# Graph network layer: normalise, gather, sum by target, convolve, scatter rows

A Trainium2 kernel in raw Bass, and a series of changes to it. Each change is traced through the code, then its result is given.

The kernel runs every node row through a dense path in 98 blocks, 49 of them in phase 0 and 49 beside the edges in phase 1, and carries 25088 padded edges through phases 1 to 5 in 49 batches of four 128-row tiles. `batches` gives each engine the same sequence of batch number, parity and per-parity count, partly unrolled and partly in a `Fori` loop. GpSimd gathers and scatters rows by index, the Tensor engine sums messages by target and applies the weights in PSUM, the Scalar engine copies PSUM out, squares, applies Relu and takes roots, the Vector engine does most of the remaining arithmetic, and sync moves rows to and from DRAM tables. Buffers such as `msg`, `sums`, `new_row` and `st_src` have two halves chosen by parity. Semaphores, most with per-batch counts, order all of it, and `Links` orders consecutive Vector instructions that depend on each other.

## The inputs

The reference program's inputs, by name, type and shape:

~~~text
x: float32 [100000, 64]
src: int32 [25000]
dst: int32 [25000]
edge_weight: float32 [25000]
L2_gnn_W1: float32 [128, 128]
L2_gnn_b1: float32 [128]
L2_gnn_W2: float32 [128, 64]
L2_gnn_b2: float32 [64]
L3_gnn_W1: float32 [64, 64]
L3_gnn_b1: float32 [64]
L3_gnn_W2: float32 [64, 64]
L3_gnn_b2: float32 [64]
~~~

## The kernel

This version passes the check below. Parts that the changes do not touch are left out, as marked.

~~~python
from contextlib import ExitStack
import concourse.bass as bass
import concourse.mybir as mybir
from concourse.alu_op_type import AluOpType as ALU
F32, I32, U8 = mybir.dt.float32, mybir.dt.int32, mybir.dt.uint8
ACT = mybir.ActivationFunctionType
AX = mybir.AxisListType
P = 128
D = 64
EPS = 1e-5
N = 100000
E = 25000
TB = 4
E_PAD = -(-E // (P * TB)) * P * TB
TILES = E_PAD // P
BATCHES = TILES // TB
PAD_DST = N + 96
MAP_ROWS = N + 352
FAR = 1 << 20
RW = 2 * P
RR = E_PAD // RW
G = 8
BLOCK = P * G
BLOCKS = -(-N // BLOCK)
def bc(ap, *shape):
    return ap.unsqueeze(len(ap.shape)).broadcast_to(list(shape))
def batches(eng, body):
    for b in range(3):
        body(b, b % 2, b // 2)
    with eng.Fori(0, (BATCHES - 5) // 2) as r:
        body(r * 2 + 3, 1, r + 1)
        body(r * 2 + 4, 0, r + 2)
    for b in range(BATCHES - 2, BATCHES):
        body(b, b % 2, b // 2)
def wait(eng, met, sem, value):
    if not isinstance(value, int):
        value = eng.snap(value)
        eng.wait_ge(*met)
    eng.wait_ge(sem, value)
class Links:
    def __init__(self, sem, per):
        self.sem, self.per = sem, per
    def begin(self, eng, n):
        self.eng, self.n, self.k = eng, n, 0
    def __call__(self, instruction):
        self.k += 1
        instruction.then_inc(self.sem, 1)
        self.eng.wait_ge(self.sem, self.n * self.per + self.k)
    def end(self):
        assert self.k == self.per, (self.k, self.per)
class Norm:
# ... lines 52 to 64 left out
    LINKS_A, LINKS_C = 2, 1
    def dve_centre(self, nc, link, y):
        link(nc.vector.tensor_reduce(self.mean[:, :], y, AX.X, ALU.add))
        link(nc.vector.tensor_scalar(self.mean_d[:, :], self.mean[:, :], 1.0 / D, None, ALU.mult))
        nc.vector.tensor_tensor(self.centred[:, :, :], y, bc(self.mean_d[:, :], P, self.g, D),
                                ALU.subtract).then_inc(self.s_centred, 1)
    def act_square(self, nc, act, n):
        act.wait_ge(self.s_centred, n + 1)
        nc.scalar.activation(self.square[:, :, :], self.centred[:, :, :], ACT.Square).then_inc(self.s_square, 1)
    def dve_total(self, nc, dve, n):
        dve.wait_ge(self.s_square, n + 1)
        nc.vector.tensor_reduce(self.total[:, :], self.square[:, :, :], AX.X, ALU.add).then_inc(self.s_total, 1)
    def act_root(self, nc, act, n, eps):
        act.wait_ge(self.s_total, n + 1)
        nc.scalar.activation(self.root[:, :], self.total[:, :], ACT.Sqrt, bias=eps,
                             scale=self.scale).then_inc(self.s_root, 1)
    def dve_scale(self, nc, dve, n, link, out):
        dve.wait_ge(self.s_root, n + 1)
        link(nc.vector.reciprocal(self.inverse[:, :], self.root[:, :]))
        return nc.vector.tensor_tensor(out, self.centred[:, :, :], bc(self.inverse[:, :], P, self.g, D), ALU.mult)
def build(nc, x, src, dst, edge_weight, w_21, b_21, w_22, b_22, w_31, b_31, w_32, b_32, out):
    ctx = ExitStack()
    with ctx:
        def sb(name, shape, dt):
            return ctx.enter_context(nc.sbuf_tensor(name, shape, dt))
        def sem(name):
            return ctx.enter_context(nc.semaphore(name))
        slot_map = nc.dram_tensor("slot_map", [MAP_ROWS, 1], I32, kind="Internal").ap()
        dst_dram = nc.dram_tensor("dst_dram", [E_PAD], F32, kind="Internal").ap()
        table = [None] + [nc.dram_tensor(f"table{k}", [2 * E_PAD, D], F32, kind="Internal").ap() for k in (1, 2, 3, 4)]
# ... lines 95 to 156 left out
        psum = [ctx.enter_context(nc.psum_tensor(f"ps{k}", [P, 512], F32)) for k in range(8)]
        DA, DB, DC, DD, EA, EB, EC, ED = psum
# ... lines 159 to 163 left out
        class Rows:
            def __init__(self, name, g, banks, hid=None):
                self.g, self.name = g, name
                self.n0 = Norm(sb, sem, f"{name}0", g, (1.0 + EPS) / D)
# ... lines 168 to 178 left out
            def y(self):
                return self.res[:, 0:self.g * D].rearrange("p (g d) -> p g d", d=D)
# ... lines 181 to 192 left out
            def act_hidden(self, act, n):
                act.wait_ge(self.s_hidp, n + 1)
                for h in range(2):
                    last = nc.scalar.activation(self.hid[:, h, :], self.hid_ps[h], ACT.Relu, bias=hid_bias[:, :])
                last.then_inc(self.s_hid, 1)
# ... lines 198 to 206 left out
            def act_copy(self, act, n, to, ready, done):
                act.wait_ge(ready, n + 1)
                nc.scalar.activation(to, self.turn[:, 0:self.g * D], ACT.Copy).then_inc(done, 1)
            def pe_conv1(self, pe, n):
                pe.wait_ge(self.s_x3t, n + 1)
                nc.tensor.matmul(self.hid_ps[0], w_conv[0][:, :], self.x2t[:, :], start=True,
                                 stop=True).then_inc(self.s_h1p, 1)
            def act_conv1(self, act, n):
                act.wait_ge(self.s_h1p, n + 1)
                nc.scalar.activation(self.h1[:, :], self.hid_ps[0], ACT.Relu, bias=conv_bias_col[:, :]).then_inc(self.s_h1, 1)
        dense = Rows("dense", G, (DA, [DB[:, :], DC[:, :]], DD))
        dense.n2 = Norm(sb, sem, "dense2", G, like=dense.n0)
        x_in = sb("x_in", [P, 2, G, D], F32)
        x_out = sb("x_out", [P, 2, G, D], F32)
        s_xin = [sem("s_xin0"), sem("s_xin1")]
        s_xout = sem("s_xout")
        s_stored = [sem("s_stored0"), sem("s_stored1")]
        link_d = Links(sem("s_link_d"), 3 * 3 + 2)
        s_dadd = sem("s_dadd")
        srows = Rows("srows", TB, (EA[:, 0:TB * D], [EC[:, 0:TB * D], ED[:, 0:TB * D]], EA[:, TB * D:2 * TB * D]), hid[:, :, 0:TB * D])
        src_x1 = sb("src_x1", [P, TB, D], F32)
        src_root = sb("src_root", [P, TB], F32)
        src_inv = sb("src_inv", [P, TB], F32)
        src_h1 = sb("src_h1", [P, TB, D], F32)
        s_root1 = sem("s_root1")
        s_x1s = sem("s_x1s")
        s_h1t = sem("s_h1t")
        s_h1o = sem("s_h1o")
        s_sst = [sem(f"s_sst{k}") for k in range(4)]
        link_s = Links(sem("s_link_s"), 2 * 3 + 2)
        s_stage = sem("s_stage")
        s_row = [sem("s_row0"), sem("s_row1")]
        s_row3 = [sem("s_row3_0"), sem("s_row3_1")]
        s_mask = sem("s_mask")
        s_scat = [sem("s_scat0"), sem("s_scat1")]
        s_msgin = [sem("s_msgin0"), sem("s_msgin1")]
        s_dstin = [sem("s_dstin0"), sem("s_dstin1")]
        s_slotin = [sem("s_slotin0"), sem("s_slotin1")]
        s_msg = sem("s_msg")
        s_same = sem("s_same")
# ... lines 247 to 262 left out
        NORM = {1: 0, 2: 1, 3: 2, 5: 3}
        def before(ph):
            return (ph - 1) * BATCHES
        def before_par(ph, par):
            return (ph - 1) * ((BATCHES + 1 - par) // 2)
        def norms(ph, n):
            return n + NORM[ph] * BATCHES
        x_blocks = x[0:(BLOCKS - 1) * BLOCK, :].rearrange("(b p g) d -> b p g d", p=P, g=G)
        out_blocks = out[0:(BLOCKS - 1) * BLOCK, :].rearrange("(b p g) d -> b p g d", p=P, g=G)
        def dense_rows(blocks, whole, b):
            if isinstance(b, int) and b == BLOCKS - 1:
                return whole[N - BLOCK:N, :].rearrange("(p g) d -> p g d", g=G)
            return blocks[b]
        def table_rows(k, b, half):
            t = table[k][half * E_PAD:(half + 1) * E_PAD, :].rearrange("(b j p) d -> b p j d", j=TB, p=P)
            return t[b]
        block = ctx.enter_context(nc.Block())
        @block.sync
        def _(sp):
# ... lines 282 to 293 left out
            sp.wait_ge(s_rows, 1)
            sp.dma_start(dst_dram.rearrange("(r c) -> r c", c=RW), rows_f[:, 1, :]).then_inc(s_dstd, 16)
            sp.wait_ge(s_dstd, 16)
            dst_rows = dst_dram.rearrange("(b a c) -> b a c", a=1, c=TB * P)
            def dense_io(b, par, k, first=False):
                if not first:
                    if not isinstance(b, int) or b >= 2:
                        wait(sp, (s_dstd, 16), dense.n0.s_centred, b - 1)
                sp.dma_start(x_in[:, par, :, :], dense_rows(x_blocks, x, b)).then_inc(s_xin[par], 16)
                if not first:
                    wait(sp, (s_dstd, 16), s_xout, b)
                    sp.dma_start(dense_rows(out_blocks, out, b - 1), x_out[:, 1 - par, :, :]).then_inc(s_stored[1 - par], 16)
            def phase0(i, par, k):
                if not isinstance(i, int) or i >= 2:
                    wait(sp, (s_dstd, 16), s_mask, i - 1)
                sp.dma_start(dst_row[:, par, :], dst_rows[i].broadcast_to([P, TB * P])).then_inc(s_row[par], 16)
                dense_io(i, par, k, first=isinstance(i, int) and i == 0)
            batches(sp, phase0)
            def phase1(i, par, k):
                dense_io(i + BATCHES, 1 - par, None)
                wait(sp, (s_dstd, 16), s_x1s, i + 1)
                sp.dma_start(table_rows(1, i, 1), src_x1[:, :, :]).then_inc(s_sst[0], 16)
                wait(sp, (s_dstd, 16), srows.s_x2, i + 1)
                sp.dma_start(table_rows(2, i, 1), srows.x2[:, :, :]).then_inc(s_sst[1], 16)
                wait(sp, (s_dstd, 16), srows.s_x3, i + 1)
                sp.dma_start(table_rows(3, i, 1), srows.x3[:, :, :]).then_inc(s_sst[2], 16)
                wait(sp, (s_dstd, 16), s_h1o, i + 1)
                sp.dma_start(table_rows(4, i, 1), src_h1[:, :, :]).then_inc(s_sst[3], 16)
                wait(sp, (s_dstd, 16), s_new, i + 1 + before(1))
                sp.dma_start(table_rows(1, i, 0), new_row[:, par, :, :]).then_inc(s_put[par], 16)
            batches(sp, phase1)
            last = BLOCKS - 1
            sp.wait_ge(s_xout, last + 1)
            sp.wait_ge(s_stored[(last - 1) % 2], 16 * (BLOCKS // 2))
            sp.dma_start(dense_rows(out_blocks, out, last), x_out[:, last % 2, :, :]).then_inc(s_stored[last % 2], 16)
            for ph in (2, 3, 4):
                def phase(i, par, k, ph=ph):
                    if ph == 3:
                        if not isinstance(i, int) or i >= 2:
                            wait(sp, (s_dstd, 16), s_tailf, i - 1)
                        sp.dma_start(dst_row[:, par, :], dst_rows[i].broadcast_to([P, TB * P])).then_inc(s_row3[par], 16)
                    wait(sp, (s_dstd, 16), s_new, i + 1 + before(ph))
                    sp.dma_start(table_rows(ph, i, 0), new_row[:, par, :, :]).then_inc(s_put[par], 16)
                batches(sp, phase)
            def phase5(i, par, k):
                if not isinstance(i, int) or i >= 2:
                    wait(sp, (s_dstd, 16), s_agg[1], i - 1)
                if isinstance(i, int) and i == 0:
                    sp.wait_ge(s_put[0], 16 * before_par(5, 0))
                    sp.wait_ge(s_put[1], 16 * before_par(5, 1))
                sp.dma_start(own_row[:, par, :, :], table_rows(4, i, 0)).then_inc(s_ownin[par], 16)
            batches(sp, phase5)
        @block.gpsimd
        def _(pool):
            nc.gpsimd.memset(far_map[:, :], FAR)
            nc.gpsimd.memset(src_r[:, :], 0)
# ... lines 350 to 359 left out
            nc.gpsimd.affine_select(out=ident[:, :], in_=ident[:, :], compare_op=ALU.not_equal, fill=1.0, base=0,
                                    pattern=[[-1, P]], channel_multiplier=1).then_inc(s_psel, 1)
            for h in range(2):
                pool.dma_start(w_self[64 * h:64 * h + 64, :], w_21[0:D, :]).then_inc(s_load_w, 16)
# ... lines 364 to 370 left out
            for to, b in ((out_bias, b_22), (conv_bias[0], b_31), (conv_bias[1], b_32)):
                for g in range(G):
                    pool.dma_start(to[0:1, g, :], b.rearrange("(a d) -> a d", a=1)).then_inc(s_load_w, 16)
            nc.gpsimd.iota(slot_i[:, :], pattern=[[P, TILES]], base=0, channel_multiplier=1).then_inc(s_psel, 1)
            nc.gpsimd.iota(own_i[:, :], pattern=[[P, TILES]], base=E_PAD, channel_multiplier=1).then_inc(s_psel, 1)
            pool.wait_ge(s_cols, 1)
            nc.gpsimd.affine_select(out=prev_f[:, :], in_=prev_f[:, :], compare_op=ALU.is_ge, fill=-1.0, base=-(P - 1),
                                    pattern=[[0, TILES]], channel_multiplier=1).then_inc(s_psel, 1)
            nc.gpsimd.affine_select(out=tail_key[:, :], in_=tail_key[:, :], compare_op=ALU.is_equal, fill=-1.0, base=0,
                                    pattern=[[1, RR], [0, 2]], channel_multiplier=-1).then_inc(s_psel, 1)
            pool.wait_ge(s_psel, 5)
            pool.wait_ge(s_map0, 16)
            def stage(pieces):
                for to, frm in pieces:
                    last = nc.gpsimd.tensor_copy(to, frm)
                last.then_inc(s_stage, 1)
                pool.wait_ge(s_stage, 1)
            def cols_of(t, i):
                return t[:, bass.ts(i, TB)]
            def phase0(i, par, k):
                pool.sem_clear(s_stage)
                if not isinstance(i, int) or i >= 2:
                    wait(pool, (s_psel, 5), s_scat[par], 16 * TB * k)
                stage([(st_src[:, par, :], cols_of(scat_i, i)), (st_val[:, par, :], cols_of(slot_i, i))])
                for j in range(TB):
                    pool.indirect_dma_start(out=slot_map, out_offset=bass.IndirectOffsetOnAxis(ap=st_src[:, par, j:j + 1], axis=0),
                                            in_=st_val[:, par, j:j + 1], in_offset=None,
                                            bounds_check=MAP_ROWS - 1, oob_is_err=False).then_inc(s_scat[par], 16)
            batches(pool, phase0)
            pool.wait_ge(s_scat[0], 16 * TB * ((BATCHES + 1) // 2))
            pool.wait_ge(s_scat[1], 16 * TB * (BATCHES // 2))
            def gather(to, rows, idx, done):
                return pool.indirect_dma_start(out=to, out_offset=None, in_=rows,
                                               in_offset=bass.IndirectOffsetOnAxis(ap=idx, axis=0)).then_inc(done, 16)
            def phase1(i, par, k):
                pool.sem_clear(s_stage)
                if not isinstance(i, int) or i >= 2:
                    wait(pool, (s_psel, 5), s_new, i - 1 + before(1))
                stage([(st_src[:, par, :], cols_of(src_i, i)), (st_dst[:, par, :], cols_of(dst_i, i))])
                for j in range(TB):
                    gather(msg[:, par, j, 0:D], x, st_src[:, par, j:j + 1], s_msgin[par])
                for j in range(TB):
                    gather(x_dst[:, par, j, :], x, st_dst[:, par, j:j + 1], s_dstin[par])
                for j in range(TB):
                    gather(got_slot[:, par, j:j + 1], slot_map, st_src[:, par, j:j + 1], s_slotin[par])
            batches(pool, phase1)
            for h in range(2):
                gather(tail_slot[:, h:h + 1], slot_map, key_i[:, h:h + 1], s_tails)
            for ph in (2, 3, 4, 5):
                pool.wait_ge(s_put[0], 16 * before_par(ph, 0))
                pool.wait_ge(s_put[1], 16 * before_par(ph, 1))
                pool.wait_ge(s_sst[ph - 2], 16 * BATCHES)
                if ph == 2:
                    pool.wait_ge(s_look, BATCHES)
                if ph == 3:
                    pool.wait_ge(s_tails, 32)
                    for h in range(2):
                        pool.indirect_dma_start(out=tail[0:RR, h, 0:D], out_offset=None, in_=table[2],
                                                in_offset=bass.IndirectOffsetOnAxis(ap=tail_slot[:, h:h + 1], axis=0),
                                                bounds_check=2 * E_PAD - 1, oob_is_err=False).then_inc(s_tailr, 16)
                if ph == 5:
                    pool.wait_ge(s_stored[0], 16 * (BLOCKS // 2))
                    pool.wait_ge(s_stored[1], 16 * (BLOCKS // 2))
                def phase(i, par, k, ph=ph):
                    pool.sem_clear(s_stage)
                    to = pair[:, par, :, 0:D] if ph == 3 else msg[:, par, :, 0:D]
                    if not isinstance(i, int) or i >= 2:
                        wait(pool, (s_psel, 5), s_new, i - 1 + before(ph))
                    stage([(st_src[:, par, :], cols_of(look_i, i))])
                    for j in range(TB):
                        gather(to[:, j, :], table[ph - 1], st_src[:, par, j:j + 1], s_msgin[par])
                    if ph == 5 and not (isinstance(i, int) and i == 0):
                        scatter(i - 1, 1 - par, k if par == 1 else k - 1)
                def scatter(i, par, k):
                    pool.sem_clear(s_stage)
                    if not isinstance(i, int) or i >= 2:
                        wait(pool, (s_psel, 5), s_scattered[par], 16 * TB * k)
                    wait(pool, (s_psel, 5), s_new, i + 1 + before(5))
                    stage([(st_dst[:, par, :], cols_of(scat_i, i))])
                    for j in range(TB):
                        pool.indirect_dma_start(out=out, out_offset=bass.IndirectOffsetOnAxis(ap=st_dst[:, par, j:j + 1], axis=0),
                                                in_=new_row[:, par, j, :], in_offset=None,
                                                bounds_check=N - 1, oob_is_err=False).then_inc(s_scattered[par], 16)
                batches(pool, phase)
            scatter(BATCHES - 1, (BATCHES - 1) % 2, (BATCHES - 1) // 2)
            pool.wait_ge(s_scattered[0], 16 * TB * ((BATCHES + 1) // 2))
            pool.wait_ge(s_scattered[1], 16 * TB * (BATCHES // 2))
        @block.scalar
        def _(act):
            act.wait_ge(s_prep, 1)
            def dense_head(b):
                dense.n0.act_square(nc, act, b)
                dense.n0.act_root(nc, act, b, eps_x2[:, :])
            def rows_mid(c, n):
                c.act_copy(act, n, c.x2t[:, :], c.s_turn, c.s_x2t)
                c.act_hidden(act, n)
            def rows_low(c, n):
                c.act_copy(act, n, c.x2t[:, :], c.s_turn3, c.s_x3t)
                c.act_conv1(act, n)
            def norm(m, n, e):
                m.act_square(nc, act, n)
                m.act_root(nc, act, n, e)
# ... lines 473 to 479 left out
            def expand(ph, i):
                if ph > 1 or not isinstance(i, int) or i >= 1:
                    act.wait_ge(s_sum, TB * i + TB * before(ph))
                nc.scalar.activation(same_f[:, :, :], same8[:, bass.ts(i, TB), :], ACT.Copy)
                nc.scalar.activation(carry_f[:, :, :], carry8[:, bass.ts(i, TB), :], ACT.Copy).then_inc(s_same, 1)
            def take_sums(ph, i, par):
                for j in range(TB):
                    act.wait_ge(s_sum, TB * i + j + 1 + TB * before(ph))
                    nc.scalar.activation(sums[:, par, j, :], sums_ps[:, j, 0:D + 2], ACT.Copy).then_inc(s_sums, 1)
            def phase0(i, par, k):
                dense_block(i)
            batches(act, phase0)
            act.wait_ge(s_mask, BATCHES)
            def phase1(i, par, k):
                b = i + BATCHES
                expand(1, i)
                norm(dense.n0, b, eps_x2[:, :])
                srows.n0.act_square(nc, act, i)
                srows.n0.act_root(nc, act, i, eps_x2[:, :])
                nc.scalar.activation(src_root[:, :], srows.n0.total[:, :], ACT.Sqrt, bias=eps_x1[:, :],
                                     scale=1.0 / D).then_inc(s_root1, 1)
                rows_mid(dense, b)
                take_sums(1, i, par)
                rows_mid(srows, i)
                norm(dense.n1, b, eps[:, :])
                norm(srows.n1, i, eps[:, :])
                norm(en, norms(1, i), eps[:, :])
                rows_low(dense, b)
                rows_low(srows, i)
                act.wait_ge(s_h1t, i + 1)
                if not isinstance(i, int) or i >= 1:
                    act.wait_ge(s_sst[3], 16 * i)
                nc.scalar.activation(src_h1[:, :, :], EA[:, 0:TB * D].rearrange("p (j d) -> p j d", d=D), ACT.Copy).then_inc(s_h1o, 1)
                norm(dense.n2, b, eps[:, :])
            batches(act, phase1)
            def phase2(i, par, k):
                expand(2, i)
                take_sums(2, i, par)
                norm(en, norms(2, i), eps[:, :])
# ... lines 519 to 521 left out
            def phase3(i, par, k):
# ... lines 523 to 526 left out
                nc.scalar.activation(hid[:, 0, :], EC[:, :], ACT.Relu, bias=hid_bias[:, :])
                nc.scalar.activation(hid[:, 1, :], ED[:, :], ACT.Relu, bias=hid_bias[:, :]).then_inc(s_hide, 1)
                act.wait_ge(s_mp, i + 1)
                nc.scalar.activation(msg[:, par, :, 0:D], EA[:, 0:TB * D].rearrange("p (j d) -> p j d", d=D), ACT.Copy).then_inc(s_msg, 1)
                take_sums(3, i, par)
                norm(en, norms(3, i), eps[:, :])
            batches(act, phase3)
            for ph in (4, 5):
                def phase(i, par, k, ph=ph):
                    expand(ph, i)
                    take_sums(ph, i, par)
                    act.wait_ge(s_aggt[ph - 4], i + 1)
                    nc.scalar.activation(feat[:, 0:TB * D], EA[:, 0:TB * D], ACT.Copy).then_inc(s_aggc[ph - 4], 1)
                    if ph == 5:
                        norm(en, norms(5, i), eps[:, :])
                batches(act, phase)
        @block.tensor
        def _(pe):
            pe.wait_ge(s_psel, 1)
            pe.wait_ge(s_rows, 1)
            for q, r in enumerate((1, 0, 3, 4)):
# ... lines 548 to 552 left out
            def rows_mid(c, n):
                c.pe_turn(pe, n, c.x2, c.s_x2, c.s_turn)
                c.pe_hidden(pe, n)
                c.pe_out(pe, n)
            def rows_low(c, n):
                c.pe_turn(pe, n, c.x3, c.s_x3, c.s_turn3)
                c.pe_conv1(pe, n)
            def dense_conv2(n):
                pe.wait_ge(dense.s_h1, n + 1)
                nc.tensor.matmul(DD[:, :], one_row[:, :], conv_bias[1][:, :, :].rearrange("p g d -> p (g d)"), start=True, stop=True)
                for q in range(G // 2):
                    last = nc.tensor.matmul(DD[:, q * P:(q + 1) * P], dense.h1[:, q * P:(q + 1) * P], w_conv[1][:, :],
                                            start=False, stop=True, skip_group_check=True)
                last.then_inc(dense.s_h2, 1)
            def sum_by_target(ph, i, par, width, message_ready):
                pe.wait_ge(s_same, i + 1 + before(ph))
                message_ready()
                if ph > 1 or not isinstance(i, int) or i >= 1:
                    pe.wait_ge(s_sums, TB * i + TB * before(ph))
                for j in range(TB):
                    nc.tensor.matmul(sums_ps[:, j, 0:width], same_f[:, j, :], msg[:, par, j, 0:width], start=j == 0, stop=True,
                                     skip_group_check=True)
                for j in range(TB):
                    carried = sums[:, par, j - 1, 0:width] if j else sums[:, 1 - par, TB - 1, 0:width]
                    if j:
                        pe.wait_ge(s_sums, TB * i + j + TB * before(ph))
                    nc.tensor.matmul(sums_ps[:, j, 0:width], carry_f[:, j, :], carried, start=False, stop=True,
                                     skip_group_check=True).then_inc(s_sum, 1)
            def phase0(i, par, k):
                rows_mid(dense, i)
                rows_low(dense, i)
                dense_conv2(i)
            batches(pe, phase0)
            def phase1(i, par, k):
                b = i + BATCHES
                rows_mid(dense, b)
                sum_by_target(1, i, par, D + 2, lambda: pe.wait_ge(s_msgin[par], 16 * TB * (k + 1 + before_par(1, par))))
                rows_mid(srows, i)
                rows_low(dense, b)
                rows_low(srows, i)
                pe.wait_ge(srows.s_h1, i + 1)
                for q in range(TB // 2):
                    last = nc.tensor.transpose(EA[:, q * P:(q + 1) * P], srows.h1[:, q * P:(q + 1) * P], ident[:, :])
                last.then_inc(s_h1t, 1)
                dense_conv2(b)
            batches(pe, phase1)
            def phase2(i, par, k):
                sum_by_target(2, i, par, D + 2, lambda: pe.wait_ge(s_msg, i + 1 + 0))
            batches(pe, phase2)
            pe.wait_ge(s_tailr, 32)
            def phase3(i, par, k):
                pe.wait_ge(s_tailf, i + 1)
                for j in range(TB):
                    last = nc.tensor.matmul(EA[:, j * P:j * P + D + 2], tail_f[:, j, :], tail[:, j % 2, :], start=True, stop=True)
                last.then_inc(s_tailp, 1)
                pe.wait_ge(s_pair, i + 1)
                for j in range(TB):
                    last = nc.tensor.transpose(EB[:, j * P:(j + 1) * P], pair[:, par, j, :], ident[:, :])
                last.then_inc(s_pairt, 1)
                pe.wait_ge(s_feat, i + 1)
                nc.tensor.matmul(EC[:, :], w_src_dst[:, :], feat[:, :], start=True, stop=True)
                nc.tensor.matmul(ED[:, :], w_self[D:2 * D, :], feat[D:2 * D, :], start=True, stop=True).then_inc(s_hidp, 1)
                pe.wait_ge(s_hide, i + 1)
                nc.tensor.matmul(EA[:, :], one_row[:, :], out_bias[:, :, :].rearrange("p g d -> p (g d)"), start=True, stop=True)
                for h in range(2):
                    for j in range(TB):
                        last = nc.tensor.matmul(EA[:, (h * TB + j) * D:(h * TB + j + 1) * D], hid[:, h, j * P:(j + 1) * P], w_out[:, :],
                                                start=False, stop=True, skip_group_check=True)
                last.then_inc(s_mp, 1)
                sum_by_target(3, i, par, D + 2, lambda: pe.wait_ge(s_msg, i + 1 + BATCHES))
            batches(pe, phase3)
            for ph in (4, 5):
                def phase(i, par, k, ph=ph):
                    sum_by_target(ph, i, par, D + 2, lambda: pe.wait_ge(s_msgin[par], 16 * TB * (k + 1 + before_par(ph, par))))
                    pe.wait_ge(s_agg[ph - 4], i + 1)
                    for q in range(TB // 2):
                        last = nc.tensor.transpose(EA[:, q * P:(q + 1) * P],
                                                   edge_y[:, 2 * q:2 * q + 2, :].rearrange("p a d -> p (a d)"), ident[:, :])
                    last.then_inc(s_aggt[ph - 4], 1)
                    pe.wait_ge(s_aggc[ph - 4], i + 1)
                    nc.tensor.matmul(EC[:, 0:TB * D], one_row[:, :], conv_bias[ph - 4][:, 0:TB, :].rearrange("p g d -> p (g d)"),
                                     start=True, stop=True)
                    for q in range(TB // 2):
                        last = nc.tensor.matmul(EC[:, q * P:(q + 1) * P], feat[:, q * P:(q + 1) * P], w_conv[ph - 4][:, :],
                                                start=False, stop=True, skip_group_check=True)
                    last.then_inc(s_conv[ph - 4], 1)
                batches(pe, phase)
        @block.vector
        def _(dve):
# ... lines 642 to 648 left out
            nc.vector.memset(tail_key[:, :], -1.0)
            nc.vector.memset(one_row[:, :], 0.0).then_inc(s_pmem, 1)
            dve.wait_ge(s_pmem, 1)
            nc.vector.memset(prev_f[:, 0:1], -1.0)
            nc.vector.memset(one_row[0:1, :], 1.0).then_inc(s_prep, 1)
            dve.wait_ge(s_load_e, 16 * 8)
            link = Links(sem("s_link_p"), 19)
# ... lines 656 to 679 left out
            nc.vector.tensor_copy(key_r[:, :], key_r[:, :]).then_inc(s_cols, 1)
            dve.wait_ge(s_psel, 5)
            nc.vector.tensor_copy(own_f[:, :], own_i[:, :])
            dve.wait_ge(s_load_w, 16 * 37)
            nc.vector.tensor_tensor(w_self[:, :], w_self[:, :], w_part[:, :], ALU.add).then_inc(s_wself, 1)
            def dense_1(b, par, k):
                dve.wait_ge(s_xin[par], 16 * (k + 1))
                dense.n0.dve_centre(nc, link_d, x_in[:, par, :, :])
            def dense_2(b):
                dense.n0.dve_total(nc, dve, b)
            def dense_3(b):
                dense.n0.dve_scale(nc, dve, b, link_d, dense.x2[:, :, :]).then_inc(dense.s_x2, 1)
            def dense_4(b):
                dve.wait_ge(dense.s_y, b + 1)
                link_d(nc.vector.tensor_tensor(dense.x3[:, :, :], dense.y(), dense.x2[:, :, :], ALU.add))
                dense.n1.dve_centre(nc, link_d, dense.x3[:, :, :])
            def dense_5(b):
                dense.n1.dve_total(nc, dve, b)
            def dense_6(b):
                dense.n1.dve_scale(nc, dve, b, link_d, dense.x3[:, :, :]).then_inc(dense.s_x3, 1)
            def dense_7(b):
                dve.wait_ge(dense.s_h2, b + 1)
                link_d(nc.vector.scalar_tensor_tensor(dense.x2[:, :, :], dense.y(), 0.0, dense.x3[:, :, :], ALU.max, ALU.add))
                dense.n2.dve_centre(nc, link_d, dense.x2[:, :, :])
            def dense_8(b):
                dense.n2.dve_total(nc, dve, b)
            def dense_9(b, par, k):
                if not isinstance(b, int) or b >= 2:
                    dve.wait_ge(s_stored[par], 16 * k)
                dense.n2.dve_scale(nc, dve, b, link_d, x_out[:, par, :, :]).then_inc(s_xout, 1)
            def phase0(i, par, k):
                link_d.begin(dve, i)
                dense_1(i, par, k)
                dve.wait_ge(s_row[par], 16 * (k + 1))
                for j in range(TB):
                    row = dst_row[:, par, j * P:(j + 1) * P]
                    t = i * TB + j
                    for to, key in ((same8, cols[:, 0, bass.ds(t, 1)]), (carry8, prev_f[:, bass.ds(t, 1)])):
                        last = nc.vector.tensor_scalar(to[:, bass.ds(t, 1), :].rearrange("p a e -> p (a e)"), row, key, None, ALU.is_equal)
                last.then_inc(s_mask, 1)
                dense_2(i)
                dense_3(i)
                dense_4(i); dense_5(i); dense_6(i); dense_7(i); dense_8(i); dense_9(i, par, k)
                link_d.end()
            batches(dve, phase0)
            def edge_norm_1(ph, y):
                en.dve_centre(nc, link_e[ph], y)
            def edge_norm_2(ph, i):
                en.dve_total(nc, dve, norms(ph, i))
            def phase1(i, par, k):
                b = i + BATCHES
                link_d.begin(dve, b)
                link_s.begin(dve, i)
                le = link_e[1]
                le.begin(dve, i)
                kd = k + BATCHES // 2 + par
                dense_1(b, 1 - par, kd)
                dve.wait_ge(s_msgin[par], 16 * TB * (k + 1 + before_par(1, par)))
                srows.n0.dve_centre(nc, link_s, msg[:, par, :, 0:D])
                dense_2(b)
                srows.n0.dve_total(nc, dve, i)
                dense_3(b)
                if not isinstance(i, int) or i >= 1:
                    dve.wait_ge(s_sst[1], 16 * i)
                    dve.wait_ge(s_sst[0], 16 * i)
                srows.n0.dve_scale(nc, dve, i, link_s, srows.x2[:, :, :]).then_inc(srows.s_x2, 1)
                dve.wait_ge(s_root1, i + 1)
                link_s(nc.vector.reciprocal(src_inv[:, :], src_root[:, :]))
                nc.vector.tensor_tensor(src_x1[:, :, :], srows.n0.centred[:, :, :], bc(src_inv[:, :], P, TB, D), ALU.mult).then_inc(s_x1s, 1)
                dve.wait_ge(s_slotin[par], 16 * TB * (k + 1))
                own = own_f[:, bass.ts(i, TB)]
                le(nc.vector.tensor_tensor(slot_d[:, 0, :], got_slot[:, par, :], own, ALU.subtract))
                le(nc.vector.scalar_tensor_tensor(slot_d[:, 1, :], got_slot[:, par, :], float(FAR), slot_d[:, 0, :], ALU.is_lt, ALU.mult))
                nc.vector.tensor_tensor(look_i[:, bass.ts(i, TB)], slot_d[:, 1, :], own, ALU.add).then_inc(s_look, 1)
                dense_4(b)
                dve.wait_ge(s_dstin[par], 16 * TB * (k + 1))
                wait(dve, (s_wself, 1), s_sums, TB * (i + 1 + before(1)))
                nc.vector.tensor_copy(count[:, bass.ts(i, TB)], sums[:, par, :, D])
                le(nc.vector.reciprocal(inv_count[:, :], sums[:, par, :, D]))
                le(nc.vector.tensor_tensor(edge_z[:, :, :], sums[:, par, :, 0:D], bc(inv_count[:, :], P, TB, D), ALU.mult))
                le(nc.vector.scalar_tensor_tensor(edge_y[:, :, :], x_dst[:, par, :, :], 3.0, edge_z[:, :, :], ALU.mult, ALU.add))
                edge_norm_1(1, edge_y[:, :, :])
                dve.wait_ge(srows.s_y, i + 1)
                if not isinstance(i, int) or i >= 1:
                    dve.wait_ge(s_sst[2], 16 * i)
                link_s(nc.vector.tensor_tensor(srows.x3[:, :, :], srows.y(), srows.x2[:, :, :], ALU.add))
                srows.n1.dve_centre(nc, link_s, srows.x3[:, :, :])
                dense_5(b)
                srows.n1.dve_total(nc, dve, i)
                edge_norm_2(1, i)
                dense_6(b)
                srows.n1.dve_scale(nc, dve, i, link_s, srows.x3[:, :, :]).then_inc(srows.s_x3, 1)
                if not isinstance(i, int) or i >= 2:
                    dve.wait_ge(s_put[par], 16 * (k + before_par(1, par)))
                le(en.dve_scale(nc, dve, norms(1, i), le, new_row[:, par, :, :]))
                nc.vector.tensor_copy(node[:, bass.ts(i, TB), :], new_row[:, par, :, :]).then_inc(s_new, 1)
                dense_7(b); dense_8(b)
                dense_9(b, 1 - par, kd)
                link_d.end(); link_s.end(); le.end()
            batches(dve, phase1)
            def phase2(i, par, k):
# ... lines 781 to 784 left out
                nc.vector.tensor_tensor(m, m, bc(cols[:, 3, bass.ts(i, TB)], P, TB, D), ALU.mult).then_inc(s_msg, 1)
                dve.wait_ge(s_sums, TB * (i + 1 + before(2)))
                le(nc.vector.tensor_tensor(edge_y[:, :, :], sums[:, par, :, 0:D], node[:, bass.ts(i, TB), :], ALU.add))
                edge_norm_1(2, edge_y[:, :, :])
                edge_norm_2(2, i)
                if not isinstance(i, int) or i >= 2:
                    dve.wait_ge(s_put[par], 16 * (k + before_par(2, par)))
                en.dve_scale(nc, dve, norms(2, i), le, new_row[:, par, :, :]).then_inc(s_new, 1)
                wait(dve, (s_wself, 1), s_new, i + 1 + before(2))
                nc.vector.tensor_copy(node[:, bass.ts(i, TB), :], new_row[:, par, :, :])
                le.end()
# ... lines 796 to 801 left out
            def phase3(i, par, k):
# ... lines 803 to 806 left out
                for j in range(TB):
                    last = nc.vector.tensor_scalar(tail_f[:, j, :], dst_row[:, par, j * P:(j + 1) * P],
                                                   tail_key[:, bass.ds(i * TB + j, 1)], None, ALU.is_equal)
                last.then_inc(s_tailf, 1)
                dve.wait_ge(s_tailp, i + 1)
                tails = EA[:, :].rearrange("p (j d) -> p j d", j=TB)
# ... lines 813 to 816 left out
                nc.vector.tensor_copy(keep[:, :], inv_deg[:, bass.ts(i, TB)]).then_inc(s_pair, 1)
                dve.wait_ge(s_sums, TB * (i + 1 + before(3)))
                selfs = EA[:, TB * D:2 * TB * D].rearrange("p (j d) -> p j d", d=D)
                le(nc.vector.tensor_tensor(edge_z[:, :, :], sums[:, par, :, 0:D], selfs, ALU.add))
# ... lines 821 to 827 left out
                dve.wait_ge(s_deg3, i + 1)
                nc.vector.tensor_tensor(new_row[:, par, :, :], own, bc(inv_root[:, bass.ts(i, TB)], P, TB, D), ALU.mult).then_inc(s_new, 1)
                le.end()
            batches(dve, phase3)
            def phase4(i, par, k):
                le = link_e[4]
                le.begin(dve, i)
                scale = bc(inv_root[:, bass.ts(i, TB)], P, TB, D)
                dve.wait_ge(s_sums, TB * (i + 1 + before(4)))
                le(nc.vector.tensor_tensor(edge_z[:, :, :], node[:, bass.ts(i, TB), :], scale, ALU.mult))
                nc.vector.tensor_tensor(edge_z[:, :, :], edge_z[:, :, :], sums[:, par, :, 0:D], ALU.add).then_inc(s_dadd, 1)
                dve.wait_ge(s_dadd, i + 1)
                nc.vector.tensor_tensor(edge_y[:, :, :], edge_z[:, :, :], scale, ALU.mult).then_inc(s_agg[0], 1)
                dve.wait_ge(s_conv[0], i + 1)
                if not isinstance(i, int) or i >= 2:
                    dve.wait_ge(s_put[par], 16 * (k + before_par(4, par)))
                nc.vector.scalar_tensor_tensor(new_row[:, par, :, :], EC[:, 0:TB * D].rearrange("p (j d) -> p j d", d=D), 0.0,
                                               scale, ALU.max, ALU.mult).then_inc(s_new, 1)
                le.end()
            batches(dve, phase4)
            def phase5(i, par, k):
                le = link_e[5]
                le.begin(dve, i)
                scale = bc(inv_root[:, bass.ts(i, TB)], P, TB, D)
                dve.wait_ge(s_sums, TB * (i + 1 + before(5)))
                dve.wait_ge(s_ownin[par], 16 * (k + 1))
                le(nc.vector.tensor_tensor(edge_z[:, :, :], own_row[:, par, :, :], sums[:, par, :, 0:D], ALU.add))
                nc.vector.tensor_tensor(edge_y[:, :, :], edge_z[:, :, :], scale, ALU.mult).then_inc(s_agg[1], 1)
                dve.wait_ge(s_conv[1], i + 1)
                le(nc.vector.scalar_tensor_tensor(edge_z[:, :, :], EC[:, 0:TB * D].rearrange("p (j d) -> p j d", d=D), 0.0,
                                                  node[:, bass.ts(i, TB), :], ALU.max, ALU.add))
                edge_norm_1(5, edge_z[:, :, :])
                edge_norm_2(5, i)
                if not isinstance(i, int) or i >= 2:
                    dve.wait_ge(s_scattered[par], 16 * TB * k)
                le(en.dve_scale(nc, dve, norms(5, i), le, new_row[:, par, :, :]))
                nc.vector.tensor_copy(keep[:, :], keep[:, :]).then_inc(s_new, 1)
                le.end()
            batches(dve, phase5)
_INS = ["x", "src", "dst", "edge_weight", "L2_gnn_W1", "L2_gnn_b1", "L2_gnn_W2", "L2_gnn_b2",
        "L3_gnn_W1", "L3_gnn_b1", "L3_gnn_W2", "L3_gnn_b2"]
def kernel(**inputs):
# ... lines 870 to 874 left out
    for name in _INS:
        a = np.ascontiguousarray(inputs[name])
        arrays[f"in_{name}"] = a
        args.append(nc.dram_tensor(f"in_{name}", a.shape, mybir.dt.from_np(a.dtype), kind="ExternalInput").ap())
    args.append(nc.dram_tensor("out_rows", (N, D), F32, kind="ExternalOutput").ap())
# ... lines 880 to 883 left out
~~~

## The check

Each version is built for the chip and then run in the instruction-level simulator with its race detector on. The run must end, and the outputs must be finite and agree with the reference within bounds. A version can fail by a data race (a PSUM bank conflict among them), a semaphore race, a deadlock, NaN or inf, wrong values, a read of memory that it has not written, or a refusal by the build. The simulator fills memory that was never written with NaN and refuses most reads of bytes that still belong to an earlier tile.

## Change 1, to the kernel above

~~~diff
--- before.py
+++ after.py
@@ -432,7 +432,6 @@
                     pool.wait_ge(s_stored[0], 16 * (BLOCKS // 2))
                     pool.wait_ge(s_stored[1], 16 * (BLOCKS // 2))
                 def phase(i, par, k, ph=ph):
-                    pool.sem_clear(s_stage)
                     to = pair[:, par, :, 0:D] if ph == 3 else msg[:, par, :, 0:D]
                     if not isinstance(i, int) or i >= 2:
                         wait(pool, (s_psel, 5), s_new, i - 1 + before(ph))
~~~

The change removes `pool.sem_clear(s_stage)` from the gpsimd `phase` of phases 2 to 5, leaving the clears in `phase0`, `phase1` and `scatter`. Two things are to be checked: whether `pool.wait_ge(s_stage, 1)` in `stage` holds each `gather` until this batch's copy into `st_src` has landed, and whether the clear in `scatter` is ordered after every earlier increment of `s_stage`.

In phase 1 each batch runs `pool.sem_clear(s_stage)`, and `stage` then adds one increment, so `s_stage` stands at 1 after batch 48. Batch 0 of phase 2 does not clear it. Its `nc.gpsimd.tensor_copy(to, frm)` from `look_i` into `st_src[:, 0, :]` will raise the count to 2 when it completes, but `pool.wait_ge(s_stage, 1)` is met at once by the increment from phase 1. The four `gather` calls then read `st_src[:, par, j:j + 1]` as their indices. The Trainium skill's GPSIMD page states that consecutive Pool instructions are no barrier between the eight cores, and that completion holds back only what waits on the semaphore. Nothing orders these reads behind the copy: a data race on `st_src`.

In phase 5, from batch 1 on, the copy in `phase` is likewise unproven when `scatter` reaches its own `pool.sem_clear(s_stage)`, so an increment and the clear are unordered. That is a second fault, but phase 2 comes three phases earlier, so the race on `st_src` is met first.

Verdict: it fails with a data race.

Result: the version failed with a data race.

~~~text
RaceCondition: Single-core race (core 0)
READ(st_src) without proper synchronization with prior op WRITE(st_src) which is Pool instruction #1041, but this READ is only synchronized with Pool instructions through #1026.
Prior Instruction I-1043 :  PL TensorCopy wait:S[s_look]>=49 out=[dt.int32@st_src_set:[[8, 128], [1, 4]]] in=[dt.int32@look_i_set:[[196, 128], [1, 4]]]  update:S[s_stage]++1
Current Instruction I-1047 :  PL DMACopy out=[dt.float32@msg_set:[[528, 128], [1, 64]]] in=[dt.float32@table1_set:[[64, 50176], [1, 64]], dt.int32@st_src_set:[[8, 128], [1, 1]], R[Pool_last_index_1045]] queue=qPoolDynamic mode=Copy oob_is_err=True cce_op=AluOpType.bypass single_packet=False ant_dge_precooked=False  update:S[s_msgin0]+=16
~~~

## Change 2, to the kernel above

~~~diff
--- before.py
+++ after.py
@@ -234,7 +234,7 @@
         s_h1o = sem("s_h1o")
         s_sst = [sem(f"s_sst{k}") for k in range(4)]
         link_s = Links(sem("s_link_s"), 2 * 3 + 2)
-        s_stage = sem("s_stage")
+        s_stage = [sem(f"s_stage{k}") for k in range(6)]
         s_row = [sem("s_row0"), sem("s_row1")]
         s_row3 = [sem("s_row3_0"), sem("s_row3_1")]
         s_mask = sem("s_mask")
@@ -380,18 +380,17 @@
                                     pattern=[[1, RR], [0, 2]], channel_multiplier=-1).then_inc(s_psel, 1)
             pool.wait_ge(s_psel, 5)
             pool.wait_ge(s_map0, 16)
-            def stage(pieces):
+            def stage(ph, n, pieces):
                 for to, frm in pieces:
                     last = nc.gpsimd.tensor_copy(to, frm)
-                last.then_inc(s_stage, 1)
-                pool.wait_ge(s_stage, 1)
+                last.then_inc(s_stage[ph], 1)
+                wait(pool, (s_psel, 5), s_stage[ph], n + 1)
             def cols_of(t, i):
                 return t[:, bass.ts(i, TB)]
             def phase0(i, par, k):
-                pool.sem_clear(s_stage)
                 if not isinstance(i, int) or i >= 2:
                     wait(pool, (s_psel, 5), s_scat[par], 16 * TB * k)
-                stage([(st_src[:, par, :], cols_of(scat_i, i)), (st_val[:, par, :], cols_of(slot_i, i))])
+                stage(0, i, [(st_src[:, par, :], cols_of(scat_i, i)), (st_val[:, par, :], cols_of(slot_i, i))])
                 for j in range(TB):
                     pool.indirect_dma_start(out=slot_map, out_offset=bass.IndirectOffsetOnAxis(ap=st_src[:, par, j:j + 1], axis=0),
                                             in_=st_val[:, par, j:j + 1], in_offset=None,
@@ -403,10 +402,9 @@
                 return pool.indirect_dma_start(out=to, out_offset=None, in_=rows,
                                                in_offset=bass.IndirectOffsetOnAxis(ap=idx, axis=0)).then_inc(done, 16)
             def phase1(i, par, k):
-                pool.sem_clear(s_stage)
                 if not isinstance(i, int) or i >= 2:
                     wait(pool, (s_psel, 5), s_new, i - 1 + before(1))
-                stage([(st_src[:, par, :], cols_of(src_i, i)), (st_dst[:, par, :], cols_of(dst_i, i))])
+                stage(1, i, [(st_src[:, par, :], cols_of(src_i, i)), (st_dst[:, par, :], cols_of(dst_i, i))])
                 for j in range(TB):
                     gather(msg[:, par, j, 0:D], x, st_src[:, par, j:j + 1], s_msgin[par])
                 for j in range(TB):
@@ -432,27 +430,27 @@
                     pool.wait_ge(s_stored[0], 16 * (BLOCKS // 2))
                     pool.wait_ge(s_stored[1], 16 * (BLOCKS // 2))
                 def phase(i, par, k, ph=ph):
-                    pool.sem_clear(s_stage)
                     to = pair[:, par, :, 0:D] if ph == 3 else msg[:, par, :, 0:D]
                     if not isinstance(i, int) or i >= 2:
                         wait(pool, (s_psel, 5), s_new, i - 1 + before(ph))
-                    stage([(st_src[:, par, :], cols_of(look_i, i))])
+                    if ph == 5 and (not isinstance(i, int) or i >= 2):
+                        wait(pool, (s_psel, 5), s_scattered[par], 16 * TB * k)
+                    pieces = [(st_src[:, par, :], cols_of(look_i, i))]
+                    if ph == 5:
+                        pieces.append((st_dst[:, par, :], cols_of(scat_i, i)))
+                    stage(ph, i, pieces)
                     for j in range(TB):
                         gather(to[:, j, :], table[ph - 1], st_src[:, par, j:j + 1], s_msgin[par])
                     if ph == 5 and not (isinstance(i, int) and i == 0):
-                        scatter(i - 1, 1 - par, k if par == 1 else k - 1)
-                def scatter(i, par, k):
-                    pool.sem_clear(s_stage)
-                    if not isinstance(i, int) or i >= 2:
-                        wait(pool, (s_psel, 5), s_scattered[par], 16 * TB * k)
+                        scatter(i - 1, 1 - par)
+                def scatter(i, par):
                     wait(pool, (s_psel, 5), s_new, i + 1 + before(5))
-                    stage([(st_dst[:, par, :], cols_of(scat_i, i))])
                     for j in range(TB):
                         pool.indirect_dma_start(out=out, out_offset=bass.IndirectOffsetOnAxis(ap=st_dst[:, par, j:j + 1], axis=0),
                                                 in_=new_row[:, par, j, :], in_offset=None,
                                                 bounds_check=N - 1, oob_is_err=False).then_inc(s_scattered[par], 16)
                 batches(pool, phase)
-            scatter(BATCHES - 1, (BATCHES - 1) % 2, (BATCHES - 1) // 2)
+            scatter(BATCHES - 1, (BATCHES - 1) % 2)
             pool.wait_ge(s_scattered[0], 16 * TB * ((BATCHES + 1) // 2))
             pool.wait_ge(s_scattered[1], 16 * TB * (BATCHES // 2))
         @block.scalar
@@ -732,7 +730,7 @@
                 link_s.begin(dve, i)
                 le = link_e[1]
                 le.begin(dve, i)
-                kd = k + BATCHES // 2 + par
+                kd = k + BATCHES // 2 + (1 - par) * 0 + (par * 1)
                 dense_1(b, 1 - par, kd)
                 dve.wait_ge(s_msgin[par], 16 * TB * (k + 1 + before_par(1, par)))
                 srows.n0.dve_centre(nc, link_s, msg[:, par, :, 0:D])
~~~

The change replaces the cleared `s_stage` with six counting semaphores, stages phase 5's `st_dst` in `phase` together with `st_src`, and respells `kd`. Two things are to be checked: whether the `s_scattered[par]` wait before `stage` keeps `st_dst[:, par, :]` intact until its earlier scatter has finished, and whether `s_stage[ph]` reaching `n + 1` proves that batch `n`'s copies have landed.

In phase 5, batch `i` writes `st_dst[:, par, :]` after `wait(pool, (s_psel, 5), s_scattered[par], 16 * TB * k)`. Before it lie `k = i // 2` batches of that parity, each scattering with four DMAs of 16, so 64k is their full count. The latest of them, `i - 2`, was issued in the body for `i - 1`. Batch `i` scatters in the body for `i + 1`, whose `stage` writes the other half. Batches 0 and 1 follow only phase 1's gathers through `st_dst`; the Vector engine waited for those on `s_dstin` before `s_new`, which led to the `s_put` counts awaited before phase 2.

`s_stage[ph]` gains one increment per batch of its phase and is never cleared, so `n + 1` needs batch `n`'s own. The increment sits on the batch's last copy. By the Trainium skill's GPSIMD page a core takes the next instruction after finishing its share of the last, and completion needs all eight cores, so every copy of the batch has landed. In `kd`, `(1 - par) * 0 + (par * 1)` equals `par`.

Verdict: it passes the check.

Result: the version passed the check.

## Change 3, on top of change 2

~~~diff
--- before.py
+++ after.py
@@ -25,13 +25,12 @@
 def bc(ap, *shape):
     return ap.unsqueeze(len(ap.shape)).broadcast_to(list(shape))
 def batches(eng, body):
-    for b in range(3):
-        body(b, b % 2, b // 2)
-    with eng.Fori(0, (BATCHES - 5) // 2) as r:
-        body(r * 2 + 3, 1, r + 1)
-        body(r * 2 + 4, 0, r + 2)
-    for b in range(BATCHES - 2, BATCHES):
-        body(b, b % 2, b // 2)
+    body(0, 0, 0)
+    with eng.Fori(0, (BATCHES - 3) // 2) as r:
+        body(r * 2 + 1, 1, r)
+        body(r * 2 + 2, 0, r + 1)
+    body(BATCHES - 2, 1, (BATCHES - 3) // 2)
+    body(BATCHES - 1, 0, (BATCHES - 1) // 2)
 def wait(eng, met, sem, value):
     if not isinstance(value, int):
         value = eng.snap(value)
@@ -311,15 +310,15 @@
             batches(sp, phase0)
             def phase1(i, par, k):
                 dense_io(i + BATCHES, 1 - par, None)
-                wait(sp, (s_dstd, 16), s_x1s, i + 1)
+                sp.wait_ge(s_x1s, i + 1)
                 sp.dma_start(table_rows(1, i, 1), src_x1[:, :, :]).then_inc(s_sst[0], 16)
-                wait(sp, (s_dstd, 16), srows.s_x2, i + 1)
+                sp.wait_ge(srows.s_x2, i + 1)
                 sp.dma_start(table_rows(2, i, 1), srows.x2[:, :, :]).then_inc(s_sst[1], 16)
-                wait(sp, (s_dstd, 16), srows.s_x3, i + 1)
+                sp.wait_ge(srows.s_x3, i + 1)
                 sp.dma_start(table_rows(3, i, 1), srows.x3[:, :, :]).then_inc(s_sst[2], 16)
-                wait(sp, (s_dstd, 16), s_h1o, i + 1)
+                sp.wait_ge(s_h1o, i + 1)
                 sp.dma_start(table_rows(4, i, 1), src_h1[:, :, :]).then_inc(s_sst[3], 16)
-                wait(sp, (s_dstd, 16), s_new, i + 1 + before(1))
+                sp.wait_ge(s_new, i + 1 + before(1))
                 sp.dma_start(table_rows(1, i, 0), new_row[:, par, :, :]).then_inc(s_put[par], 16)
             batches(sp, phase1)
             last = BLOCKS - 1
@@ -330,14 +329,14 @@
                 def phase(i, par, k, ph=ph):
                     if ph == 3:
                         if not isinstance(i, int) or i >= 2:
-                            wait(sp, (s_dstd, 16), s_tailf, i - 1)
+                            sp.wait_ge(s_tailf, i - 1)
                         sp.dma_start(dst_row[:, par, :], dst_rows[i].broadcast_to([P, TB * P])).then_inc(s_row3[par], 16)
-                    wait(sp, (s_dstd, 16), s_new, i + 1 + before(ph))
+                    sp.wait_ge(s_new, i + 1 + before(ph))
                     sp.dma_start(table_rows(ph, i, 0), new_row[:, par, :, :]).then_inc(s_put[par], 16)
                 batches(sp, phase)
             def phase5(i, par, k):
                 if not isinstance(i, int) or i >= 2:
-                    wait(sp, (s_dstd, 16), s_agg[1], i - 1)
+                    sp.wait_ge(s_agg[1], i - 1)
                 if isinstance(i, int) and i == 0:
                     sp.wait_ge(s_put[0], 16 * before_par(5, 0))
                     sp.wait_ge(s_put[1], 16 * before_par(5, 1))
@@ -384,7 +383,7 @@
                 for to, frm in pieces:
                     last = nc.gpsimd.tensor_copy(to, frm)
                 last.then_inc(s_stage[ph], 1)
-                wait(pool, (s_psel, 5), s_stage[ph], n + 1)
+                pool.wait_ge(s_stage[ph], n + 1)
             def cols_of(t, i):
                 return t[:, bass.ts(i, TB)]
             def phase0(i, par, k):
~~~

The change peels fewer batches in `batches` and, in most of sync's waits and in `stage`, calls `wait_ge` directly instead of `wait`. Two things are to be checked: whether a register-valued `wait_ge` without the `snap` and the already met wait still orders the DMA behind its producer, and whether the waits remain correct for batches 1 and 2 now inside the loop.

On sync, `wait` snapped a register value, waited on `(s_dstd, 16)` and then on the named semaphore. `s_dstd` had reached 16 at `sp.wait_ge(s_dstd, 16)` before phase 0, so that pair ordered nothing more. The order comes from counts such as `sp.wait_ge(s_x1s, i + 1)`: the instruction that writes `src_x1` adds one per batch. The value is a plain expression of the loop variable, the form `act.wait_ge(self.s_centred, n + 1)` already uses. Each wait still precedes its `dma_start`, and the Trainium skill's DMA page says the issuing sequencer waits before dispatch. In `stage`, the iotas are covered by the remaining `pool.wait_ge(s_psel, 5)`, and the copies by `n + 1`.

Batch 1 now meets the `i >= 2` guards. On sync `i - 1` is 0, and gpsimd's `s_scat[1]` asks for 0. `s_new` asks for `before(ph)`, all from earlier phases. The Vector engine's `s_put[1]` asks for 16 times 24 stores per earlier phase from phase 1 on, which need nothing from this one. Batch 2, with `k` 1, asks for the same counts as it did with integers.

Verdict: it passes the check.

Result: the version passed the check.

## Change 4, on top of change 2

~~~diff
--- before.py
+++ after.py
@@ -25,13 +25,12 @@
 def bc(ap, *shape):
     return ap.unsqueeze(len(ap.shape)).broadcast_to(list(shape))
 def batches(eng, body):
-    for b in range(3):
-        body(b, b % 2, b // 2)
-    with eng.Fori(0, (BATCHES - 5) // 2) as r:
-        body(r * 2 + 3, 1, r + 1)
-        body(r * 2 + 4, 0, r + 2)
-    for b in range(BATCHES - 2, BATCHES):
-        body(b, b % 2, b // 2)
+    body(0, 0, 0)
+    with eng.Fori(0, (BATCHES - 3) // 2) as r:
+        body(r * 2 + 1, 1, r)
+        body(r * 2 + 2, 0, r + 1)
+    body(BATCHES - 2, 1, (BATCHES - 3) // 2)
+    body(BATCHES - 1, 0, (BATCHES - 1) // 2)
 def wait(eng, met, sem, value):
     if not isinstance(value, int):
         value = eng.snap(value)
@@ -611,11 +610,10 @@
                 nc.tensor.matmul(EC[:, :], w_src_dst[:, :], feat[:, :], start=True, stop=True)
                 nc.tensor.matmul(ED[:, :], w_self[D:2 * D, :], feat[D:2 * D, :], start=True, stop=True).then_inc(s_hidp, 1)
                 pe.wait_ge(s_hide, i + 1)
-                nc.tensor.matmul(EA[:, :], one_row[:, :], out_bias[:, :, :].rearrange("p g d -> p (g d)"), start=True, stop=True)
                 for h in range(2):
                     for j in range(TB):
                         last = nc.tensor.matmul(EA[:, (h * TB + j) * D:(h * TB + j + 1) * D], hid[:, h, j * P:(j + 1) * P], w_out[:, :],
-                                                start=False, stop=True, skip_group_check=True)
+                                                start=True, stop=True)
                 last.then_inc(s_mp, 1)
                 sum_by_target(3, i, par, D + 2, lambda: pe.wait_ge(s_msg, i + 1 + BATCHES))
             batches(pe, phase3)
~~~

The change peels fewer batches in `batches`, and in phase 3 drops the `out_bias` matmul into `EA` and gives each output matmul `start=True`. Two things are to be checked: whether the eight `start=True` matmuls leave each other's finished columns of `EA` intact, and whether the messages and `selfs` read from `EA` match the reference without `out_bias` from that matmul.

The eight output matmuls write `EA[:, (h * TB + j) * D:(h * TB + j + 1) * D]`, which are eight disjoint blocks of 64 columns filling all 512. With `start=True` each clears the written-bits of the whole bank and overwrites its own block. The Trainium skill's PSUM page says that such a matmul clears bits and not data, and no block is added to again, so the finished columns stay intact.

The removed matmul multiplied `one_row`, which is zero but for `nc.vector.memset(one_row[0:1, :], 1.0)`, by `out_bias`, whose row 0 holds `b_22` eight times. It put `b_22` into every block, and the outputs were added to it. Now `ACT.Copy` moves `EA[:, 0:TB * D]` into `msg` with no bias, and `selfs` is the other 256 columns, added to `sums` directly. Every message and every self term lacks `b_22`, in all 49 batches. A centring takes away one mean per row, so it cannot stand in for 64 separate entries. `edge_z` is therefore wrong, and so are the outputs built on it.

Verdict: it gives wrong values.

Result: the version gave wrong values.

~~~text
output 0 (100000, 64): relative error 3.317e-02 (under 2e-2 is asked for); farthest at (97934, 35): -0.580859363079071 for -0.2553838789463043
~~~

## Change 5, on top of change 2

~~~diff
--- before.py
+++ after.py
@@ -25,13 +25,12 @@
 def bc(ap, *shape):
     return ap.unsqueeze(len(ap.shape)).broadcast_to(list(shape))
 def batches(eng, body):
-    for b in range(3):
-        body(b, b % 2, b // 2)
-    with eng.Fori(0, (BATCHES - 5) // 2) as r:
-        body(r * 2 + 3, 1, r + 1)
-        body(r * 2 + 4, 0, r + 2)
-    for b in range(BATCHES - 2, BATCHES):
-        body(b, b % 2, b // 2)
+    body(0, 0, 0)
+    with eng.Fori(0, (BATCHES - 3) // 2) as r:
+        body(r * 2 + 1, 1, r)
+        body(r * 2 + 2, 0, r + 1)
+    body(BATCHES - 2, 1, (BATCHES - 3) // 2)
+    body(BATCHES - 1, 0, (BATCHES - 1) // 2)
 def wait(eng, met, sem, value):
     if not isinstance(value, int):
         value = eng.snap(value)
@@ -611,7 +610,6 @@
                 nc.tensor.matmul(EC[:, :], w_src_dst[:, :], feat[:, :], start=True, stop=True)
                 nc.tensor.matmul(ED[:, :], w_self[D:2 * D, :], feat[D:2 * D, :], start=True, stop=True).then_inc(s_hidp, 1)
                 pe.wait_ge(s_hide, i + 1)
-                nc.tensor.matmul(EA[:, :], one_row[:, :], out_bias[:, :, :].rearrange("p g d -> p (g d)"), start=True, stop=True)
                 for h in range(2):
                     for j in range(TB):
                         last = nc.tensor.matmul(EA[:, (h * TB + j) * D:(h * TB + j + 1) * D], hid[:, h, j * P:(j + 1) * P], w_out[:, :],
~~~

The change peels fewer batches in `batches` and removes phase 3's `out_bias` matmul into `EA`, leaving the output matmuls at `start=False`. Two things are to be checked: whether every column of `EA` that those matmuls write has its written-bit clear or holds only what should be added to, and whether batches 1 and 2 keep correct guards and counts as loop iterations.

In phase 3 the Tensor engine first writes `EA[:, j * P:j * P + D + 2]` for four `j`, each with `start=True`. The Trainium skill's PSUM page says each such matmul clears the bits of the whole bank and sets those of its own columns. After `j = 3` only columns 384 to 449 are set. Up to the output matmuls the engine writes `EB`, `EC` and `ED`, never `EA`. The output matmuls run with `start=False`: they overwrite where the bit is clear and add where it is set. Columns 384 to 447 are the block `h = 1`, `j = 2`, so the tail product is added into `selfs` of tile 2, and its columns 448 and 449 are added into tile 3.

The removed matmul also brought `b_22` into all eight blocks, and now none has it. This second fault stops nothing either; both reach `edge_z` and spoil the outputs.

Batches 1 and 2 are sound: 23 trips give batches 1 to 46 with `k` equal to `b // 2`, and at batch 1 a guard such as `s_tailf, i - 1` asks for 0.

Verdict: it gives wrong values.

Result: the version gave wrong values.

~~~text
output 0 (100000, 64): relative error 3.322e-02 (under 2e-2 is asked for); farthest at (13935, 16): 1.1118565797805786 for 0.17248791456222534
~~~
